# A change to a kernel

A Trainium2 kernel in raw Bass. Each change is traced through the code before it is run; then its result is given, and at the end why.

## The inputs

From the reference program:

~~~python
kernel_name = 'mk_decoder_postln_d1_seqx_r8_a6f1b9'
~~~

The reference program's inputs, by name, type and shape:

~~~text
x: float32 [4, 256, 512]
ctx_4096: float32 [4, 64, 512]
mask_1x1xSxS2_ff0: float32 [1, 1, 256, 64]
L0_attn_qkv_w: float32 [512, 1536]
L0_attn_qkv_b: float32 [1536]
L0_attn_out_w: float32 [512, 512]
L0_attn_out_b: float32 [512]
L0_xattn_q_proj_w: float32 [4096, 512]
L0_xattn_k_proj_w: float32 [1024, 512]
L0_xattn_v_proj_w: float32 [1024, 512]
L0_xattn_o_proj_w: float32 [512, 4096]
L0_xattn_q_norm_w: float32 [128]
L0_xattn_k_norm_w: float32 [128]
L0_ffn_gate_w: float32 [8, 512]
L0_ffn_base_w: float32 [512, 512]
L0_ffn_base_b: float32 [512]
L0_ffn_lora_A: float32 [8, 16, 512]
L0_ffn_lora_B: float32 [8, 512, 16]
~~~

## The kernel

This version passes the check below. Parts that the changes do not touch are left out, as marked.

~~~python
from contextlib import ExitStack
import concourse.bass as bass
from concourse import mybir
ALU = mybir.AluOpType
ACT = mybir.ActivationFunctionType
AX = mybir.AxisListType
F32 = mybir.dt.float32
F32R = mybir.dt.float32r
BF16 = mybir.dt.bfloat16
P = 128
B, SEQ, E = 4, 256, 512
NT = B * SEQ // P
KC = E // P
H, D = 32, 16
HQ = H // 4
NI = B * HQ
XH, XG, XD, XS = 32, 8, 128, 64
XR = XH // XG
NE, R = 8, 16
HB = P // 2
NM = SEQ // HB - 1
NC = 4 + NM
# ... lines 23 to 29 left out
def decoder_layer(nc, xT, x, ctxT, mask, wqkv, qkvb, wout, outb, wqT, wkT, wvT, woT, qn, kn,
                  gateT, baseT, baseb, loraAT, loraB, rope, ident, causal, order, out):
    with ExitStack() as ctx:
        base_at = 16512
        def at(name, kb, shape, dt):
            return nc.alloc_sbuf_tensor_at(name, shape, dt, offset=base_at + int(kb * KB))
        def sem(name):
            return ctx.enter_context(nc.semaphore(name))
        ps = ctx.enter_context(nc.psum_tensor("ps", [P, 8, 512], F32))
        KTx = at("KTx", 0, [P, XG, B * XS], F32)
# ... lines 40 to 46 stand in the diff
        mhalf = at("mhalf", c0 + 1.75, [P, 8], F32)
        orders = at("orders", c0 + 1.78125, [P, NE], F32)
        wqn = at("wqn", c0 + 1.8125, [P, 1], F32)
        wkn = at("wkn", c0 + 1.875, [P, 1], F32)
        wqk = at("wqk", c0 + 1.9375, [P, 1], F32)
        small = at("small", c0 + 2, [P, 256], F32)
        junk = at("junk", 207, [P, P], F32)
        ones = at("ones", 207.5, [P, 32], F32)
        ctxraw = at("ctxraw", 20, [P, KC, B * XS], F32)
# ... lines 56 to 59 left out
        ctxs = at("ctxs", 166, [P, 2, KC, B * XS], F32R)
        kvs = at("kvs", 174, [P, 2, 2, KC, 512], F32R)
        vx = at("vx", 20, [P, NI, 2, 4, D], F32)
# ... lines 63 to 75 left out
        att = at("att", 88, [P, NI, 2, 64], F32)
# ... lines 77 to 86 left out
        x1T = at("x1T", 40, [P, 2, KC, B * SEQ], F32R)
        wqs = at("wqs", 72, [P, XR, 2, KC, P], F32R)
        wxs = at("wxs", 88, [P, XR, 2, E], F32R)
        vwa = at("vwa", 104, [P, 2, 2, 2, E], F32R)
        vwb = at("vwb", 191, [P, 2, 2, 2, E], F32R)
# ... lines 92 to 98 stand in the diff
        wqraw = at("wqraw", 158, [P, XR, KC, P], F32)
        wxraw = at("wxraw", 166, [P, XR, E], F32)
        prob = at("prob", 174, [P, 2, 8, 2, XS], F32)
# ... lines 102 to 108 left out
        x2T = at("x2T", 40, [P, 2, KC, B * SEQ], F32R)
# ... lines 110 to 116 left out
        d_const, d_ctx, d_wo, d_f, d_crow, d_bias = map(
            sem, ("d_const", "d_ctx", "d_wo", "d_f", "d_crow", "d_bias"))
        d_stk = [sem(f"d_stk{b}") for b in range(B)]
        d_out, d_base = sem("d_out"), sem("d_base")
        d_kv = {n: sem(f"d_kv{n}") for n in range(1, 4)}
        d_ident = sem("d_ident")
        d_kv0 = [sem(f"d_kv0_{k}") for k in range(KC)]
        d_w = [sem(f"d_w{n}") for n in range(3)]
        d_x = [sem(f"d_x{n}") for n in range(2)]
        d_xres = [sem(f"d_xres{n}") for n in range(2)]
        d_wq = [sem(f"d_wq{n}") for n in range(XR)]
        d_wx = [sem(f"d_wx{n}") for n in range(XR)]
        consts_ready, dve_consts = sem("consts_ready"), sem("dve_consts")
        ctx_hi, ctx_lo, kv_hi, kv_lo = map(sem, ("ctx_hi", "ctx_lo", "kv_hi", "kv_lo"))
        k_mm, k_sq, k_ms, k_r, k_nat, k_tr, k_done = map(
            sem, ("k_mm", "k_sq", "k_ms", "k_r", "k_nat", "k_tr", "k_done"))
        v_mm, v_done = sem("v_mm"), sem("v_done")
        w_hi, w_lo, w0_hi, w0_lo = map(sem, ("w_hi", "w_lo", "w0_hi", "w0_lo"))
        x_hi, x_lo = sem("x_hi"), sem("x_lo")
        qkv_mm, qkv_free, rope_step, rope_done = map(sem, ("qkv_mm", "qkv_free", "rope_step", "rope_done"))
        crow_done, qk_tr, qk_raw, qk_hi, qk_lo = map(sem, ("crow_done", "qk_tr", "qk_raw", "qk_hi", "qk_lo"))
        s_mm, s_max, m_tr, m_sb, m_zero, t_mm, s_exp = map(
            sem, ("s_mm", "s_max", "m_tr", "m_sb", "m_zero", "t_mm", "s_exp"))
        v_ready, pv, ot_sb, ob_mm, o_rec, o_norm = map(
            sem, ("v_ready", "pv", "ot_sb", "ob_mm", "o_rec", "o_norm"))
        wo_hi, wo_lo, a_copy, a_tr, a_hi, a_lo, o_mm, o_res, o_sum = map(
            sem, ("wo_hi", "wo_lo", "a_copy", "a_tr", "a_hi", "a_lo", "o_mm", "o_res", "o_sum"))
        o_stat, o_ve, o_rstd, x1_done, x1_tr, x1_hi, x1_free = map(
# ... lines 145 to 151 stand in the diff
        vw_mm, vw_hi, vw_free, y_mm, y_add = map(sem, ("vw_mm", "vw_hi", "vw_free", "y_mm", "y_add"))
        b_hi, b_lo, f_stat, f_ve, f_rstd, f_x2, f_tr, f_hi, f_lo, f_bias = map(
            sem, ("b_hi", "b_lo", "f_stat", "f_ve", "f_rstd", "f_x2", "f_tr", "f_hi", "f_lo", "f_bias"))
        g_mm, g_sb, r_step, r_exp = map(sem, ("g_mm", "g_sb", "r_step", "r_exp"))
        l_low, l_tr, l_sb, l_mm, h_sum, h_stat, h_ve, h_rstd, h_out = map(
# ... lines 157 to 163 stand in the diff
        def heads(ap, n):
            return ap.rearrange("p (a b) -> p a b", a=n)
# ... lines 166 to 182 left out
        def const_of(par):
            first = 64 * par + 2 * D
            return slice(first, first + NC), first
        def rotated(t):
# ... lines 187 to 192 stand in the diff
            return (7, 4, 2, 3, 5, 6, 0, 1)[t]
        LOW_BANK = 1
        def last_bank(t):
            return (0, 1, 0, 1, 7, 4, 2, 3)[t]
        def summed(t):
            return 8 * (XG - 1) + t - 1
# ... lines 199 to 202 left out
        def col(first, t):
            return small[:, first + t:first + t + 1]
# ... lines 205 to 209 left out
        def _(sp):
# ... lines 211 to 221 left out
            for dst, src in ((identf[:], ident), (causf[:], causal), (wqn[:], qn), (wkn[:], kn)):
                sp.dma_start(dst, src).then_inc(d_ident, 16)
# ... lines 224 to 231 stand in the diff
                sp.wait_ge(x_hi, t - 1)
                sp.dma_start(xraw[:, t % 2], xT[t]).then_inc(d_x[t % 2], 16)
            def stack_rows(b, par, hp, group):
                rows = slice(D * (2 * hp + par), D * (2 * hp + par + 1))
                row = 64 * par + (0, D, 2 * D + NC)[group]
                pieces = (slice(0, 4, 2), slice(0, 4, 3), slice(1, 3))[group]
# ... lines 238 to 248 left out
            def const_rows(slot):
                for par in range(2):
                    own = slice(64 * par + 2 * D, 64 * par + 2 * D + NC)
# ... lines 252 to 277 left out
            for b in range(2, B):
# ... lines 279 to 283 left out
            sp.dma_start(outbs[:], outb.partition_broadcast(P)).then_inc(d_bias, 16)
# ... lines 285 to 287 left out
            for j in range(XR):
                sp.dma_start(wqraw[:, j], wqT[j]).then_inc(d_wq[j], 16)
            for j in range(XR):
                sp.dma_start(wxraw[:, j], woT[j]).then_inc(d_wx[j], 16)
            with sp.Fori(1, NT // 2) as u:
# ... lines 293 to 298 stand in the diff
            sp.dma_start(garaw[:, :, NE:], loraAT).then_inc(d_f, 16)
            sp.dma_start(lbs[:], loraB).then_inc(d_f, 16)
            def wq_load(g, j):
                sp.wait_ge(wq_lo, XR * g + j - (XR - 1))
                sp.wait_ge(wq_hi, XR * g + j - (XR - 1))
                sp.dma_start(wqraw[:, j], wqT[XR * g + j]).then_inc(d_wq[j], 16)
            def wx_load(g, j):
                sp.wait_ge(wx_lo, XR * g + j - (XR - 1))
                sp.wait_ge(wx_hi, XR * g + j - (XR - 1))
                sp.dma_start(wxraw[:, j], woT[XR * g + j]).then_inc(d_wx[j], 16)
            for j in range(XR):
                wq_load(1, j)
            with sp.Fori(2, XG) as g:
                for j in range(3):
                    wq_load(g, j)
                for j in range(XR):
# ... lines 315 to 318 left out
            sp.wait_ge(wq_lo, XR * XG)
            sp.wait_ge(wq_hi, XR * XG)
# ... lines 321 to 326 left out
        def _(pool):
            def minus(hi, lo, raw):
                return nc.gpsimd.tensor_tensor(lo, raw, hi.bitcast(F32), ALU.subtract)
            nc.gpsimd.memset(ones[:], 1.0).then_inc(consts_ready, 1)
# ... lines 331 to 353 left out
            nc.gpsimd.memset(vst[:], 1.0).then_inc(v_ready, 1)
            pool.wait_ge(v_ready, 1)
            pool.wait_ge(qkv_free, 3 * NT + 6)
            def v_copy(i):
# ... lines 358 to 361 left out
                nc.gpsimd.tensor_copy(vst[:, i % 2, :, :, 0:D], vx[:, i]).then_inc(v_ready, 1)
            def clear_shift(i):
                pool.wait_ge(t_mm, 4 * i + 4)
                pool.wait_ge(v_ready, i + 4)
# ... lines 366 to 394 left out
            def biased_residual(t):
                pool.wait_ge(d_xres[t % 2], 16 * (t // 2) + 16)
                nc.gpsimd.tensor_tensor(xres[:, t % 2], xres[:, t % 2], outbs[:], ALU.add).then_inc(o_res, 1)
# ... lines 398 to 411 left out
            def prob_of(j):
                return prob[:, j // 2, :, j % 2, :]
            def query_rms(h):
                pool.wait_ge(n_sb, h + 1)
# ... lines 416 to 425 stand in the diff
                                        ALU.subtract).then_inc(p_sub, 1)
            def over_sum(h, j):
                pool.wait_ge(p_rec, h + 1)
                nc.gpsimd.tensor_tensor(prob_of(j), prob_of(j), over(small[:, 104:112], XS),
                                        ALU.mult).then_inc(p_norm, 1)
# ... lines 431 to 433 left out
            def finish(g):
                h = XR * g + 3
# ... lines 436 to 439 left out
            def attend(g):
                h = XR * g
# ... lines 442 to 466 left out
            def last_attend():
# ... lines 468 to 491 left out
                over_sum(h + 3, 3)
# ... lines 493 to 498 stand in the diff
                for j in range(3):
# ... lines 500 to 510 left out
            with pool.Fori(2, XG - 1) as g:
                finish(g - 1)
                attend(g)
            finish(XG - 2)
# ... lines 515 to 518 left out
            def biased(t):
                pool.wait_ge(f_x2, t + 1)
                nc.gpsimd.tensor_tensor(yacc[:, t], basebs[:], x2c[:, t % 2], ALU.subtract).then_inc(f_bias, 1)
# ... lines 522 to 533 left out
        def _(act):
            def copy(dst, src):
                return nc.scalar.activation(dst, src, ACT.Copy)
# ... lines 537 to 542 left out
            def kv_high(n):
                for k in range(KC):
# ... lines 545 to 550 left out
                    copy(kvs[:, n % 2, 0, k], kvraw[:, n, k]).then_inc(kv_hi, 1)
            def key_squares(u):
                act.wait_ge(k_mm, u + 1)
                for g in range(4):
                    act.wait_ge(k_sq, 4 * u + g)
                    nc.scalar.activation(junk[:], ps[:, u, g * XD:(g + 1) * XD], ACT.Square,
                                         accum_out=small[:, 4 * u + g:4 * u + g + 1]).then_inc(k_sq, 1)
            def first_x_high(s):
                act.wait_ge(d_x[s], 16)
                copy(xs[:, s, 0], xraw[:, s]).then_inc(x_hi, 1)
            def w_high(n):
                act.wait_ge(d_w[n], 16)
                copy(ws[:, 0, n], wraw[:, n]).then_inc(w_hi, 1)
# ... lines 564 to 568 left out
            def value_out(v):
                act.wait_ge(v_mm, v + 1)
                copy(VTx[:, 2 * v:2 * v + 2], heads(ps[:, 6 + v % 2, :], 2)).then_inc(v_done, 1)
# ... lines 572 to 587 left out
            def qk_high(t, a):
# ... lines 589 to 591 left out
                copy(compact(t, 2 * a), heads(ps[:, turned_bank(t, a), :], 4)).then_inc(qk_hi, 1)
            def x_high(t):
                act.wait_ge(d_x[t % 2], 16 * (t // 2) + 16)
                act.wait_ge(qkv_mm, 3 * t - 3)
                copy(xs[:, t % 2, 0], xraw[:, t % 2]).then_inc(x_hi, 1)
# ... lines 597 to 615 left out
            def x1_parts(t):
                act.wait_ge(x1_tr, t + 1)
                copy(x1T[:, 0, :, t * P:(t + 1) * P], heads(ps[:, 6 + t % 2, :], 4)).then_inc(x1_hi, 1)
            def norm1(t):
                s = t % 2
                act.wait_ge(o_stat, 2 * t + 2)
                centred(x1d[:, s], ro[:, s], small[:, 140 + 2 * s:141 + 2 * s]).then_inc(o_cent, 1)
# ... lines 623 to 625 left out
            def const_rows(par):
                own, first = const_of(par)
# ... lines 628 to 637 left out
                for r in range(2):
                    head = first + 2 * par + r
                    for m in range(NM + 1):
                        seg = slice(m * HB, (m + 1) * HB)
                        at_ = 203 + NM * r + m
                        src = small[own, at_:at_ + 1] if m else identf[own, head:head + 1]
# ... lines 644 to 659 left out
            def qk_copy(t, a):
                act.wait_ge(qk_tr, 2 * t + a + 1)
                copy(qkraw[:, t - NT + 2, a], heads(ps[:, turned_bank(t, a), :], 4)).then_inc(qk_raw, 1)
# ... lines 663 to 690 left out
            act.wait_ge(pv, NI)
# ... lines 692 to 716 left out
            def q_parts(g, j, nh):
                act.wait_ge(q_mm, 8 * g + 2 * j + nh + 1)
                sl = slice(nh * 512, nh * 512 + 512)
                nc.scalar.activation(sq[:, j % 2, sl], ps[:, nh, :], ACT.Square)
# ... lines 721 to 730 stand in the diff
            def vw_high(g, n):
                act.wait_ge(vw_mm, 8 * g + n + 2)
                pair, head = n // 4, n % 4
                for d in range(2):
                    last = copy(vws(2 * pair + d)[XS * (head % 2):XS * (head % 2 + 1), 0, head // 2, :],
                                ps[XS * d:XS * (d + 1), 5 + n % 2, :])
                last.then_inc(vw_hi, 1)
            def exp_of(g, j):
                act.wait_ge(p_sub, XR * g + j + 1)
                p = prob[:, j // 2, :, j % 2, :]
                nc.scalar.activation(p, p, ACT.Exp).then_inc(p_exp, 1)
            def wx_high(g, j):
                act.wait_ge(d_wx[j], 16 * g + 16)
                act.wait_ge(vw_mm, 8 * g + 1)
                copy(wxs[:, j, 0], wxraw[:, j]).then_inc(wx_hi, 1)
            def z_high(g):
                act.wait_ge(vw_mm, 8 * g + 1)
                copy(vsp[:, 0], VTx[:, g, :]).then_inc(z_hi, 1)
            def first_group():
                keys_copy(0)
# ... lines 751 to 772 stand in the diff
                q_parts(g, 0, 0)
                xt_high(g - 1, 0)
                q_parts(g, 0, 1)
# ... lines 776 to 782 stand in the diff
                q_parts(g, 1, 1)
# ... lines 784 to 790 stand in the diff
                vw_high(g - 1, 4)
# ... lines 792 to 804 stand in the diff
                g, f = XG - 1, XG - 2
                def base_high(k):
                    copy(bases[:, 0, k], baseraw[:, k]).then_inc(b_hi, 1)
# ... lines 808 to 810 left out
                q_parts(g, 0, 1)
# ... lines 812 to 818 stand in the diff
                xt_high(f, 2)
                vw_high(f, 2)
                vw_high(f, 3)
# ... lines 822 to 828 stand in the diff
                vw_high(f, 6)
                vw_high(f, 7)
                wx_high(g, 0)
# ... lines 832 to 838 stand in the diff
                q_parts(g, 3, 1)
                act.wait_ge(d_f, 48)
                copy(gas[:, 0], garaw[:]).then_inc(b_hi, 1)
# ... lines 842 to 848 stand in the diff
                base_high(3)
# ... lines 850 to 868 left out
            def x2_parts(t):
                act.wait_ge(f_tr, t + 1)
                copy(x2T[:, 0, :, t * P:(t + 1) * P], heads(ps[:, x2_bank(t), :], 4)).then_inc(f_hi, 1)
            def gates_out(t):
                act.wait_ge(g_mm, t + 1)
                copy(gl[:, t], ps[:, gate_bank(t), 0:NE + P]).then_inc(g_sb, 1)
            def norm2(t):
                s = t % 2
                act.wait_ge(f_stat, 2 * t + 2)
                centred(x2d[:, s], yacc[:, t], small[:, 156 + 2 * s:157 + 2 * s]).then_inc(f_cent, 1)
# ... lines 879 to 892 left out
            for n in range(2):
                act.wait_ge(l_tr, n + 1)
                copy(lowT[:, 4 * n:4 * n + 4], heads(ps[:, LOW_BANK, :], 4)).then_inc(l_sb, 1)
            for t in range(NT):
                mean = 208 + 2 * (t % 4)
                act.wait_ge(h_stat, 2 * t + 2)
                centred(fout[:, t], fo[:, t % 4], small[:, mean:mean + 1]).then_inc(h_cent, 1)
                act.wait_ge(h_cent, t + 1)
                act.wait_ge(h_rstd, t + 1)
                scaled(fout[:, t], fout[:, t], small[:, 220 + t % 4:221 + t % 4]).then_inc(h_out, 1)
        @block.vector
        def _(dve):
            tt = nc.vector.tensor_tensor
            def high(hi, raw):
                return nc.vector.tensor_copy(hi, raw)
            def stats(src, at6, at2, step, n):
                nc.vector.bn_stats(small[:, at6:at6 + 6], src).then_inc(step, 1)
                dve.wait_ge(step, n + 1)
                dve.sem_inc(dve_passed, 1)
                nc.vector.bn_aggr(small[:, at2:at2 + 2], small[:, at6:at6 + 6]).then_inc(step, 1)
# ... lines 913 to 915 left out
            dve.sem_inc(xt_lo, 1)
# ... lines 917 to 920 left out
            def key_ms(u):
                dve.wait_ge(k_sq, 4 * u + 4)
                nc.vector.tensor_scalar(small[:, 16 + 4 * u:20 + 4 * u], small[:, 4 * u:4 * u + 4], 1.0 / XD, EPS,
                                        ALU.mult, ALU.add).then_inc(k_ms, 1)
            def key_scale(u):
                dve.wait_ge(k_r, u + 1)
                tt(heads(knat[:, u], 4), heads(ps[:, u, :], 4), over(small[:, 32 + 4 * u:36 + 4 * u], XD),
                   ALU.mult).then_inc(k_nat, 1)
# ... lines 929 to 938 left out
            def w_low(n):
                dve.wait_ge(w_hi, n)
                dve.wait_ge(d_w[n], 16)
                tt(ws[:, 1, n], wraw[:, n], ws[:, 0, n].bitcast(F32), ALU.subtract).then_inc(w_lo, 1)
            tt(ctxs[:, 1], ctxraw[:], ctxs[:, 0].bitcast(F32), ALU.subtract).then_inc(ctx_lo, 1)
# ... lines 944 to 960 left out
            for par in range(2):
                own, first = const_of(par)
# ... lines 963 to 992 left out
            def rotate(t, step):
# ... lines 994 to 997 left out
                if step < 2:
                    half = slice((1 - n) * D // 2, (2 - n) * D // 2)
                    own = slice(n * D // 2, (n + 1) * D // 2)
# ... lines 1001 to 1010 left out
            def value_rows(t):
                u, s = t // 2, t % 2
                dve.wait_ge(qkv_mm, 3 * t + 3)
                tt(vx[:, u * HQ:(u + 1) * HQ, s, :, 0:D],
                   ps[:, 3 * s + 2, :].rearrange("p (a j d) -> p a j d", a=HQ, j=4),
                   qkvbs[:, 2].rearrange("p (a j d) -> p a j d", a=HQ, j=4), ALU.add).then_inc(qkv_free, 1)
            def qk_low(t, a):
                dve.wait_ge(qk_hi, 2 * t + a + 1)
                tt(compact(t, 2 * a + 1), heads(ps[:, turned_bank(t, a), :], 4), compact(t, 2 * a).bitcast(F32),
                   ALU.subtract).then_inc(qk_lo, 1)
# ... lines 1021 to 1034 left out
            def ot_out(i):
# ... lines 1036 to 1038 left out
                nc.vector.tensor_copy(ot[:], ps[:, 7, 0:SEQ]).then_inc(ot_sb, 1)
            out_of = ps[:, 7, SEQ:].rearrange("p (h d) -> p h d", d=2 * D)
            def norm_out(i):
                dve.wait_ge(ob_mm, i + 1)
                nc.vector.reciprocal(small[:, 192:200], out_of[:, :, D]).then_inc(o_rec, 1)
                dve.wait_ge(o_rec, i + 1)
                tt(att[:, i].rearrange("p c (j d) -> p (c j) d", d=D), out_of[:, :, 0:D], over(small[:, 192:200], D),
                   ALU.mult).then_inc(o_norm, 1)
# ... lines 1047 to 1074 left out
            def x1_low(t):
                dve.wait_ge(x1_hi, t + 1)
                own = slice(t * P, (t + 1) * P)
                tt(x1T[:, 1, :, own], heads(ps[:, 6 + t % 2, :], 4), x1T[:, 0, :, own].bitcast(F32),
                   ALU.subtract).then_inc(x1_free, 1)
            def layer1a(t):
# ... lines 1081 to 1085 left out
                tt(ro[:, s], ps[:, s, :], xres[:, s], ALU.add).then_inc(o_sum, 1)
# ... lines 1087 to 1100 left out
            ot_out(NI - 1)
            a_low(3)
            norm_out(NI - 1)
# ... lines 1104 to 1114 left out
            def mean_square(g, j):
                dve.wait_ge(n_mm, XR * g + j + 1)
                nc.vector.transpose(nrow[:], ps[:, 3, 0:SEQ]).then_inc(n_tr, 1)
# ... lines 1118 to 1128 stand in the diff
                                        ).then_inc(p_max, 1)
            def row_sum(g, j):
                dve.wait_ge(p_exp, XR * g + j + 1)
                nc.vector.tensor_reduce(small[:, 96:104], prob[:, j // 2, :, j % 2, :], AX.X, ALU.add
                                        ).then_inc(p_sum, 1)
                dve.wait_ge(p_sum, XR * g + j + 1)
# ... lines 1135 to 1143 stand in the diff
                for d in range(2):
                    own = slice(XS * (head % 2), XS * (head % 2 + 1))
                    last = tt(vws(2 * pair + d)[own, 1, head // 2, :], ps[XS * d:XS * (d + 1), 5 + n % 2, :],
                              vws(2 * pair + d)[own, 0, head // 2, :].bitcast(F32), ALU.subtract)
                last.then_inc(vw_free, 1)
            def y_sum(g, b, c):
                dve.wait_ge(y_mm, 8 * g + 2 * b + c + 1)
                tt(yacc[:, 2 * b + c], yacc[:, 2 * b + c], ps[:, y_bank(c), :], ALU.subtract).then_inc(y_add, 1)
            def last_sum(t):
                dve.wait_ge(y_mm, 8 * (XG - 1) - 4 + t + 1)
                tt(yacc[:, t], yacc[:, t], ps[:, last_bank(t), :], ALU.subtract).then_inc(y_add, 1)
# ... lines 1155 to 1157 left out
            def first_wx_low(j):
                dve.wait_ge(wx_hi, j + 1)
                tt(wxs[:, j, 1], wxraw[:, j], wxs[:, j, 0].bitcast(F32), ALU.subtract).then_inc(wx_lo, 1)
            def first_z_low():
                dve.wait_ge(z_hi, 1)
                tt(vsp[:, 1], VTx[:, 0], vsp[:, 0].bitcast(F32), ALU.subtract).then_inc(z_lo, 1)
# ... lines 1164 to 1169 stand in the diff
                first_wx_low(0)
# ... lines 1171 to 1176 stand in the diff
                first_wx_low(2)
# ... lines 1178 to 1188 stand in the diff
                xt_low(g - 1, 0)
                row_max(g - 1, 3)
                row_sum(g - 1, 3)
# ... lines 1192 to 1197 stand in the diff
                xt_low(g - 1, 2)
                row_max(g, 0)
                vw_low(g - 1, 2)
                vw_low(g - 1, 3)
                xt_low(g - 1, 3)
# ... lines 1203 to 1208 stand in the diff
                row_max(g, 1)
                vw_low(g - 1, 4)
                vw_low(g - 1, 5)
                next_wq(g, 2)
# ... lines 1213 to 1218 stand in the diff
                row_max(g, 2)
                y_sum(g - 1, 1, 1)
# ... lines 1221 to 1226 stand in the diff
                y_sum(g - 1, 3, 0)
                y_sum(g - 1, 3, 1)
            def last_group():
                g, f = XG - 1, XG - 2
                xt_low(f, 0)
                row_max(f, 3)
# ... lines 1233 to 1238 stand in the diff
                row_max(g, 0)
                xt_low(f, 2)
                vw_low(f, 2)
                vw_low(f, 3)
# ... lines 1243 to 1248 stand in the diff
                row_max(g, 1)
                vw_low(f, 6)
                vw_low(f, 7)
# ... lines 1252 to 1263 stand in the diff
                row_max(g, 3)
# ... lines 1265 to 1291 left out
            def x2_low(t):
                dve.wait_ge(f_hi, t + 1)
                own = slice(t * P, (t + 1) * P)
# ... lines 1295 to 1333 left out
            for n in range(2):
                own = slice(4 * n, 4 * n + 4)
# ... lines 1336 to 1340 left out
            def layer3a(t):
# ... lines 1342 to 1345 left out
                tt(fo[:, t % 4], yacc[:, t], ps[:, f_bank(t), :], ALU.subtract).then_inc(h_sum, 1)
                dve.wait_ge(h_sum, t + 1)
                stats(fo[:, t % 4], 168 + 6 * (t % 2), mean_of(t), h_stat, 2 * t)
                nc.vector.tensor_scalar(small[:, 216 + t % 4:217 + t % 4], small[:, mean_of(t) + 1:mean_of(t) + 2], EPS,
                                        None, ALU.add).then_inc(h_ve, 1)
# ... lines 1351 to 1353 left out
        def _(pe):
            mm = nc.tensor.matmul
# ... lines 1356 to 1360 left out
            def turn(dst, src):
                return nc.tensor.transpose(dst, src, identf[:])
# ... lines 1363 to 1380 left out
            for v in range(4):
# ... lines 1382 to 1384 left out
                for g in range(2):
                    own = slice((2 * (v % 2) + g) * XD, (2 * (v % 2) + g + 1) * XD)
# ... lines 1387 to 1462 left out
            def natural(i, c):
# ... lines 1464 to 1479 left out
                for par in range(2):
                    for t in range(2):
                        blk = slice(t * HB, (t + 1) * HB)
                        own = slice(c * P + t * HB, c * P + (t + 1) * HB)
# ... lines 1484 to 1491 left out
            def turned(i, kc):
# ... lines 1493 to 1504 left out
                for par in range(2):
                    for t in range(2):
                        blk = slice(t * HB, (t + 1) * HB)
                        own = slice(kc * P + t * HB, kc * P + (t + 1) * HB)
# ... lines 1509 to 1511 left out
            def values(i):
                pe.wait_ge(s_exp, 4 * i + 4)
                pe.wait_ge(v_ready, i + 2)
# ... lines 1515 to 1572 left out
            def queries(g, j, nh):
                pe.wait_ge(wq_lo, XR * g + j + 1)
# ... lines 1575 to 1578 left out
            turn_out(NI - 1)
# ... lines 1580 to 1593 left out
            turn_x1(NT - 1)
# ... lines 1595 to 1623 stand in the diff
                    pe.wait_ge(xt_lo, 4 * g + k + 1)
                    if k == 0:
                        pe.wait_ge(y_add, 8 * g + 2)
                else:
                    pe.wait_ge(q_free, 8 * XG + 2)
                    if k >= 2:
                        pe.wait_ge(xt_lo, 4 * g + k)
                for q in range(4):
                    t = 4 * (k % 2) + q
                    last = turn(ps[:, bank, q * P:(q + 1) * P],
                                prob[:, k // 2, t].rearrange("p h k -> p (h k)"))
                last.then_inc(xt_mm, 1)
            def values_out(g, n):
                pe.wait_ge(z_lo, g + 1)
                pe.wait_ge(wx_lo, XR * g + n % 4 + 1)
# ... lines 1639 to 1643 left out
            def outputs(g, b, c):
                pe.wait_ge(xt_lo, 4 * g + 5)
# ... lines 1646 to 1648 left out
                for i, (p, a, w) in enumerate(n):
                    last = mm(ps[:, y_bank(c), :], pT[:, a, p, 2 * b + c, :], vws(b)[:, w, p, :],
                              start=i == 0, stop=i == 5)
                last.then_inc(y_mm, 1)
            def last_outputs(g, t):
                pe.wait_ge(xt_lo, 4 * g + 5)
                pe.wait_ge(vw_free, 8 * g + 4 * (t // 4) + 6)
                held = t >= NT // 2
                if g == XG - 2:
# ... lines 1658 to 1664 stand in the diff
                ends = g == XG - 1
                for i, (p, a, w) in enumerate(n):
                    last = mm(ps[:, last_bank(t), :], pT[:, a, p, t, :], vws(t // 2)[:, w, p, :],
                              start=i == 0 and not (held and ends), stop=i == 5 and ends)
                if ends:
                    last.then_inc(y_mm, 1)
            def first_group():
                queries(0, 0, 1)
                for j in range(3):
# ... lines 1674 to 1684 stand in the diff
                turn_probs(g - 1, 1)
# ... lines 1686 to 1692 stand in the diff
                values_out(g - 1, 3)
                turn_probs(g - 1, 3)
# ... lines 1695 to 1701 stand in the diff
                values_out(g - 1, 5)
                queries(g, 3, 0)
                outputs(g - 1, 1, 0)
# ... lines 1705 to 1717 stand in the diff
                turn_probs(g, 0)
                queries(g + 1, 0, 1)
            def last_group():
                g, f = XG - 1, XG - 2
                turn_probs(f, 1)
                queries(g, 1, 0)
# ... lines 1724 to 1730 stand in the diff
                values_out(f, 3)
                turn_probs(f, 3)
                queries(g, 2, 0)
# ... lines 1734 to 1762 stand in the diff
                turn_probs(g, 3, 1)
                values_out(g, 5)
                last_outputs(g, 0)
                values_out(g, 6)
                last_outputs(g, 1)
                values_out(g, 7)
                last_outputs(g, 2)
                last_outputs(g, 3)
# ... lines 1771 to 1773 left out
            with pe.Fori(1, XG - 1) as g:
# ... lines 1775 to 1804 left out
            def lora(t):
                pe.wait_ge(l_sb, t // 4 + 1)
                mm(ps[:, f_bank(t), :], lowT[:, t], lbs[:], start=False, stop=True).then_inc(l_mm, 1)
# ... lines 1808 to 1844 left out
def tables(np):
# ... lines 1846 to 1849 left out
    rope = np.stack([np.concatenate([cos, cos], -1), np.concatenate([-sin, sin], -1)], 1)
    rope = rope.reshape(2, P, 2, D).transpose(1, 0, 2, 3)
# ... lines 1852 to 1889 left out
~~~

## The check

Each version is built for the chip and then run in the instruction-level simulator with its race detector on. The run must end, and the outputs must be finite and agree with the reference within bounds. A version can fail by a data race, a semaphore race, a deadlock, NaN or inf, wrong values, a read of memory that it has not written, or a refusal by the build. The simulator fills memory that was never written with NaN and refuses most reads of bytes that still belong to an earlier tile.

## Change 1, to the kernel above

~~~diff
--- before.py
+++ after.py
@@ -40,7 +40,6 @@
         VTx = at("VTx", 8, [P, XG, B * XS], F32)
         c0 = 16
         identf = at("identf", c0, [P, P], F32)
-        maskx = at("maskx", c0 + 0.5, [P, 2, XS], F32)
         causb = at("causb", c0 + 1, [P, P], BF16)
         diagb = at("diagb", c0 + 1.25, [P, P], BF16)
         ropes = at("ropes", c0 + 1.5, [P, 2, 2, D], F32)
@@ -92,7 +91,7 @@
         pT = at("pT", 120, [P, 2, 2, 8, P], F32R)
         vsp = at("vsp", 136, [P, 2, B * XS], F32R)
         nrow = at("nrow", 138, [P, SEQ], F32)
-        sT = at("sT", 20, [P, 2, SEQ], F32)
+        maskx = at("maskx", 20, [P, NT, XS], F32)
         keyc = at("keyc", 22, [P, B * XS], F32)
         qT = at("qT", 142, [P, 2, B * SEQ], F32)
         sq = at("sq", 150, [P, 2, B * SEQ], F32)
@@ -145,7 +144,7 @@
             sem, ("o_stat", "o_ve", "o_rstd", "x1_done", "x1_tr", "x1_hi", "x1_free"))
         wq_hi, wq_lo, wx_hi, wx_lo = map(sem, ("wq_hi", "wq_lo", "wx_hi", "wx_lo"))
         q_mm, q_free, n_mm, n_tr, sx_mm = map(sem, ("q_mm", "q_free", "n_mm", "n_tr", "sx_mm"))
-        st_sb, st_tr, key_sb = sem("st_sb"), sem("st_tr"), sem("key_sb")
+        st_sb, key_sb = sem("st_sb"), sem("key_sb")
         n_sb, n_r, p_scaled, p_masked, p_max, p_sub, p_exp, p_sum, p_rec, p_norm = map(
             sem, ("n_sb", "n_r", "p_scaled", "p_masked", "p_max", "p_sub", "p_exp", "p_sum", "p_rec", "p_norm"))
         xt_mm, xt_hi, xt_lo, z_hi, z_lo = map(sem, ("xt_mm", "xt_hi", "xt_lo", "z_hi", "z_lo"))
@@ -157,7 +156,7 @@
             sem, ("l_low", "l_tr", "l_sb", "l_mm", "h_sum", "h_stat", "h_ve", "h_rstd", "h_out"))
         o_cent, f_cent, h_cent, neg_bias = map(sem, ("o_cent", "f_cent", "h_cent", "neg_bias"))
         dve_passed = sem("dve_passed")
-        NCONST, NIDENT = 4, 4
+        NCONST, NIDENT = 3, 4
         NSTK = 24 * 16
         def over(ap, n):
             return ap.unsqueeze(len(ap.shape)).broadcast_to([*ap.shape, n])
@@ -187,6 +186,10 @@
             return qlast if t == NT - 1 else qrot
         def top_of(i, c):
             return small[:, 112 + 8 * (i % 2) + 4 * c:116 + 8 * (i % 2) + 4 * c]
+        def token_blocks(a, k):
+            return pT[:, a, k // 2].rearrange("p (b c) (q j) -> p c q b j", c=2, q=4)[:, k % 2]
+        def four_blocks(bank):
+            return ps[:, bank, :].rearrange("p (q b j) -> p q b j", q=4, b=B)
         def vws(b):
             return (vwa, vwb)[b // 2][:, b % 2]
         def f_bank(t):
@@ -224,8 +227,7 @@
             w_load(1)
             sp.dma_start(qkvbs[:].rearrange("p a b -> p (a b)"), qkvb.partition_broadcast(P)).then_inc(d_const, 16)
             w_load(2)
-            for dst, src in ((ropes[:], rope), (maskx[:], mask.rearrange("(c p) k -> p c k", p=P)),
-                             (orders[:], order.partition_broadcast(P))):
+            for dst, src in ((ropes[:], rope), (orders[:], order.partition_broadcast(P))):
                 sp.dma_start(dst, src).then_inc(d_const, 16)
             def x_load(t):
                 sp.wait_ge(x_lo, t - 1)
@@ -293,6 +295,10 @@
                 for s in range(2):
                     sp.wait_ge(o_sum, 2 * u + s - 1)
                     sp.dma_start(xres[:, s], x[2 * u + s]).then_inc(d_xres[s], 16)
+            sp.wait_ge(v_ready, NI + 1)
+            for b in range(B):
+                sp.dma_start(maskx[32 * b:32 * (b + 1)], mask.rearrange("(n j) k -> j n k", j=32)
+                             ).then_inc(d_const, 16)
             sp.wait_ge(o_mm, NT)
             sp.dma_start(basebs[:], baseb.partition_broadcast(P)).then_inc(d_bias, 16)
             sp.dma_start(garaw[:, :, 0:NE], gateT).then_inc(d_f, 16)
@@ -416,10 +422,8 @@
                 nc.gpsimd.tensor_tensor(small[:, 80:88], small[:, 72:80], mhalf[:], ALU.pow).then_inc(n_r, 1)
             def add_mask(h, j):
                 p = prob_of(j)
-                m = maskx[:].unsqueeze(1).broadcast_to([P, B, 2, XS])
                 pool.wait_ge(p_scaled, h + 1)
-                nc.gpsimd.tensor_tensor(p.rearrange("p (b c) k -> p b c k", b=B),
-                                        p.rearrange("p (b c) k -> p b c k", b=B), m, ALU.add).then_inc(p_masked, 1)
+                nc.gpsimd.tensor_tensor(p, p, maskx[:], ALU.add).then_inc(p_masked, 1)
             def less_max(h, j):
                 pool.wait_ge(p_max, h + 1)
                 nc.gpsimd.tensor_tensor(prob_of(j), prob_of(j), over(small[:, 88:96], XS),
@@ -493,6 +497,7 @@
                 for k in range(KC):
                     base_low(k)
             def first_attend():
+                pool.wait_ge(d_const, 16 * (NCONST + B))
                 wq_low(4, 0)
                 query_rms(0)
                 add_mask(0, 0)
@@ -721,10 +726,7 @@
                 copy(qT[:, j % 2, sl], ps[:, nh, :]).then_inc(q_free, 1)
             def xt_high(g, k, bank=4):
                 act.wait_ge(xt_mm, 4 * g + k + 1)
-                copy(pT[:, 0, k // 2, 4 * (k % 2):4 * (k % 2) + 4, :], heads(ps[:, bank, :], 4)).then_inc(xt_hi, 1)
-            def scores_copy(g, j):
-                act.wait_ge(sx_mm, XR * g + j + 1)
-                copy(sT[:].rearrange("p a k -> p (a k)"), ps[:, 2, :]).then_inc(st_sb, 1)
+                copy(token_blocks(0, k), four_blocks(bank)).then_inc(xt_hi, 1)
             def keys_copy(g):
                 act.wait_ge(sx_mm, XR * g)
                 copy(keyc[:], KTx[:, g, :]).then_inc(key_sb, 1)
@@ -751,22 +753,18 @@
                 q_parts(0, 0, 0)
                 q_parts(0, 0, 1)
                 q_parts(0, 1, 0)
-                scores_copy(0, 0)
                 q_parts(0, 1, 1)
                 wx_high(0, 0)
                 wx_high(0, 1)
                 q_parts(0, 2, 0)
                 exp_of(0, 0)
-                scores_copy(0, 1)
                 q_parts(0, 2, 1)
                 wx_high(0, 2)
                 wx_high(0, 3)
                 z_high(0)
                 q_parts(0, 3, 0)
                 exp_of(0, 1)
-                scores_copy(0, 2)
                 q_parts(0, 3, 1)
-                scores_copy(0, 3)
                 exp_of(0, 2)
             def group(g):
                 keys_copy(g)
@@ -776,7 +774,6 @@
                 exp_of(g - 1, 3)
                 q_parts(g, 1, 0)
                 xt_high(g - 1, 1)
-                scores_copy(g, 0)
                 vw_high(g - 1, 0)
                 vw_high(g - 1, 1)
                 xt_high(g - 1, 2)
@@ -784,7 +781,6 @@
                 vw_high(g - 1, 2)
                 vw_high(g - 1, 3)
                 xt_high(g - 1, 3)
-                scores_copy(g, 1)
                 exp_of(g, 0)
                 q_parts(g, 2, 0)
                 q_parts(g, 2, 1)
@@ -792,13 +788,11 @@
                 vw_high(g - 1, 5)
                 exp_of(g, 1)
                 q_parts(g, 3, 0)
-                scores_copy(g, 2)
                 vw_high(g - 1, 6)
                 vw_high(g - 1, 7)
                 for j in range(XR):
                     wx_high(g, j)
                 q_parts(g, 3, 1)
-                scores_copy(g, 3)
                 z_high(g)
                 exp_of(g, 2)
             def last_group():
@@ -812,7 +806,6 @@
                 xt_high(f, 1)
                 exp_of(f, 3)
                 q_parts(g, 1, 0)
-                scores_copy(g, 0)
                 vw_high(f, 0)
                 vw_high(f, 1)
                 q_parts(g, 1, 1)
@@ -822,7 +815,6 @@
                 xt_high(f, 3)
                 exp_of(g, 0)
                 q_parts(g, 2, 0)
-                scores_copy(g, 1)
                 vw_high(f, 4)
                 vw_high(f, 5)
                 q_parts(g, 2, 1)
@@ -832,7 +824,6 @@
                 wx_high(g, 1)
                 exp_of(g, 1)
                 q_parts(g, 3, 0)
-                scores_copy(g, 2)
                 z_high(g)
                 wx_high(g, 2)
                 wx_high(g, 3)
@@ -842,7 +833,6 @@
                 act.wait_ge(d_base, 16)
                 act.wait_ge(q_mm, 8 * XG)
                 base_high(0)
-                scores_copy(g, 3)
                 exp_of(g, 2)
                 base_high(1)
                 base_high(2)
@@ -1118,11 +1108,15 @@
                 dve.wait_ge(n_tr, XR * g + j + 1)
                 sums = nrow[:].rearrange("p (n e) -> p n e", e=32)[:, :, 0]
                 nc.vector.tensor_scalar(small[:, 72:80], sums, 1.0 / XD, EPS, ALU.mult, ALU.add).then_inc(n_sb, 1)
+            def turn_scores(g, j):
+                dve.wait_ge(sx_mm, XR * g + j + 1)
+                nc.vector.transpose(prob[:, j // 2, :, j % 2, :].rearrange("p t (a i) -> p a t i", a=2),
+                                    ps[:, 2, :].rearrange("p (a t i) -> p a t i", a=2, t=NT)).then_inc(st_sb, 1)
             def scores_out(g, j):
-                dve.wait_ge(st_tr, XR * g + j + 1)
+                dve.wait_ge(st_sb, XR * g + j + 1)
                 dve.wait_ge(n_r, XR * g + j + 1)
-                tt(prob[:, j // 2, :, j % 2, :], heads(ps[:, 2, :], 8), over(small[:, 80:88], XS), ALU.mult
-                   ).then_inc(p_scaled, 1)
+                p = prob[:, j // 2, :, j % 2, :]
+                tt(p, p, over(small[:, 80:88], XS), ALU.mult).then_inc(p_scaled, 1)
             def row_max(g, j):
                 dve.wait_ge(p_masked, XR * g + j + 1)
                 nc.vector.tensor_reduce(small[:, 88:96], prob[:, j // 2, :, j % 2, :], AX.X, ALU.max
@@ -1135,9 +1129,8 @@
                 nc.vector.reciprocal(small[:, 104:112], small[:, 96:104]).then_inc(p_rec, 1)
             def xt_low(g, k, bank=4):
                 dve.wait_ge(xt_hi, 4 * g + k + 1)
-                own = slice(4 * (k % 2), 4 * (k % 2) + 4)
-                tt(pT[:, 1, k // 2, own, :], heads(ps[:, bank, :], 4), pT[:, 0, k // 2, own, :].bitcast(F32),
-                   ALU.subtract).then_inc(xt_lo, 1)
+                tt(token_blocks(1, k), four_blocks(bank), token_blocks(0, k).bitcast(F32), ALU.subtract
+                   ).then_inc(xt_lo, 1)
             def vw_low(g, n):
                 dve.wait_ge(vw_hi, 8 * g + n + 1)
                 pair, head = n // 4, n % 4
@@ -1164,6 +1157,7 @@
             def first_group():
                 next_wq(0, 0)
                 mean_square(0, 0)
+                turn_scores(0, 0)
                 scores_out(0, 0)
                 row_max(0, 0)
                 next_wq(0, 1)
@@ -1171,6 +1165,7 @@
                 row_sum(0, 0)
                 first_wx_low(1)
                 mean_square(0, 1)
+                turn_scores(0, 1)
                 scores_out(0, 1)
                 row_max(0, 1)
                 next_wq(0, 2)
@@ -1178,11 +1173,13 @@
                 row_sum(0, 1)
                 first_wx_low(3)
                 mean_square(0, 2)
+                turn_scores(0, 2)
                 scores_out(0, 2)
                 first_z_low()
                 row_max(0, 2)
                 next_wq(0, 3)
                 mean_square(0, 3)
+                turn_scores(0, 3)
                 row_sum(0, 2)
                 scores_out(0, 3)
             def group(g):
@@ -1192,6 +1189,7 @@
                 next_wq(g, 0)
                 xt_low(g - 1, 1)
                 mean_square(g, 0)
+                turn_scores(g, 0)
                 vw_low(g - 1, 0)
                 vw_low(g - 1, 1)
                 scores_out(g, 0)
@@ -1203,6 +1201,7 @@
                 next_wq(g, 1)
                 row_sum(g, 0)
                 mean_square(g, 1)
+                turn_scores(g, 1)
                 y_sum(g - 1, 0, 0)
                 scores_out(g, 1)
                 y_sum(g - 1, 0, 1)
@@ -1213,6 +1212,7 @@
                 row_sum(g, 1)
                 y_sum(g - 1, 1, 0)
                 mean_square(g, 2)
+                turn_scores(g, 2)
                 vw_low(g - 1, 6)
                 vw_low(g - 1, 7)
                 scores_out(g, 2)
@@ -1221,6 +1221,7 @@
                 next_wq(g, 3)
                 y_sum(g - 1, 2, 0)
                 mean_square(g, 3)
+                turn_scores(g, 3)
                 y_sum(g - 1, 2, 1)
                 row_sum(g, 2)
                 scores_out(g, 3)
@@ -1233,6 +1234,7 @@
                 xt_low(f, 1)
                 row_sum(f, 3)
                 mean_square(g, 0)
+                turn_scores(g, 0)
                 vw_low(f, 0)
                 scores_out(g, 0)
                 vw_low(f, 1)
@@ -1243,6 +1245,7 @@
                 xt_low(f, 3)
                 row_sum(g, 0)
                 mean_square(g, 1)
+                turn_scores(g, 1)
                 vw_low(f, 4)
                 scores_out(g, 1)
                 vw_low(f, 5)
@@ -1252,12 +1255,14 @@
                 row_sum(g, 1)
                 y_sum(f, 0, 0)
                 mean_square(g, 2)
+                turn_scores(g, 2)
                 scores_out(g, 2)
                 row_max(g, 2)
                 y_sum(f, 0, 1)
                 row_sum(g, 2)
                 y_sum(f, 1, 0)
                 mean_square(g, 3)
+                turn_scores(g, 3)
                 y_sum(f, 1, 1)
                 scores_out(g, 3)
                 vw_low(g, 0)
@@ -1595,29 +1600,18 @@
             def norms_scores(g, j):
                 h = XR * g + j
                 pe.wait_ge(q_free, 8 * g + 2 * j + 4)
-                pe.wait_ge(p_scaled, h)
+                pe.wait_ge(st_sb, h)
                 pe.wait_ge(key_sb, g + 1)
-                squares = sq[:, j % 2].rearrange("p (n t) -> p n t", t=P)
-                for q in range(4):
-                    own = slice(32 * q, 32 * (q + 1))
-                    last = mm(ps[own, 3, 0:SEQ].rearrange("p (n t) -> p n t", t=32), ones[:], squares[:, :, own],
+                for b in range(B):
+                    last = mm(ps[32 * b:32 * (b + 1), 3, 0:SEQ], ones[:], sq[:, j % 2, b * SEQ:(b + 1) * SEQ],
                               start=True, stop=True)
                 last.then_inc(n_mm, 1)
-                for pair in range(2):
-                    for d in range(2):
-                        b = 2 * pair + d
-                        last = mm(ps[XS * d:XS * (d + 1), 2, pair * SEQ:(pair + 1) * SEQ],
-                                  keyc[:, b * XS:(b + 1) * XS], qT[:, j % 2, b * SEQ:(b + 1) * SEQ],
-                                  start=True, stop=True)
+                for a in range(2):
+                    for b in range(B):
+                        keys = slice(b * XS + 32 * a, b * XS + 32 * (a + 1))
+                        last = mm(ps[32 * b:32 * (b + 1), 2, a * SEQ:(a + 1) * SEQ], keyc[:, keys],
+                                  qT[:, j % 2, b * SEQ:(b + 1) * SEQ], start=True, stop=True)
                 last.then_inc(sx_mm, 1)
-            def turn_scores(g, j):
-                h = XR * g + j
-                pe.wait_ge(st_sb, h + 1)
-                natural_ = ps[:, 2, :].rearrange("p (a d c k) -> p a d c k", a=2, d=2, c=2)
-                for pair in range(2):
-                    for c in range(2):
-                        last = turn(natural_[:, pair, :, c, :], sT[:, pair, c * P:(c + 1) * P])
-                last.then_inc(st_tr, 1)
             def turn_probs(g, k, bank=4):
                 pe.wait_ge(p_norm, XR * g + 2 * (k // 2) + 2)
                 if bank == 4:
@@ -1658,7 +1652,7 @@
                     if t < 6:
                         pe.wait_ge(y_add, 8 * g + t + 1)
                     else:
-                        pe.wait_ge(p_scaled, XR * XG)
+                        pe.wait_ge(st_sb, XR * XG)
                 elif 2 <= t < 4:
                     pe.wait_ge(y_add, summed(t - 2))
                 n = [(p, a, w) for p in range(2) for a, w in PASSES]
@@ -1674,11 +1668,9 @@
                     queries(0, j + 1, 0)
                     norms_scores(0, j)
                     queries(0, j + 1, 1)
-                    turn_scores(0, j)
                 queries(1, 0, 0)
                 norms_scores(0, 3)
                 turn_probs(0, 0)
-                turn_scores(0, 3)
                 queries(1, 0, 1)
             def group(g):
                 queries(g, 1, 0)
@@ -1686,7 +1678,6 @@
                 norms_scores(g, 0)
                 values_out(g - 1, 0)
                 values_out(g - 1, 1)
-                turn_scores(g, 0)
                 turn_probs(g - 1, 2)
                 queries(g, 1, 1)
                 values_out(g - 1, 2)
@@ -1695,7 +1686,6 @@
                 norms_scores(g, 1)
                 queries(g, 2, 0)
                 outputs(g - 1, 0, 0)
-                turn_scores(g, 1)
                 queries(g, 2, 1)
                 outputs(g - 1, 0, 1)
                 values_out(g - 1, 4)
@@ -1705,13 +1695,11 @@
                 norms_scores(g, 2)
                 values_out(g - 1, 6)
                 values_out(g - 1, 7)
-                turn_scores(g, 2)
                 queries(g, 3, 1)
                 outputs(g - 1, 1, 1)
                 outputs(g - 1, 2, 0)
                 norms_scores(g, 3)
                 outputs(g - 1, 2, 1)
-                turn_scores(g, 3)
                 outputs(g - 1, 3, 0)
                 outputs(g - 1, 3, 1)
                 queries(g + 1, 0, 0)
@@ -1724,7 +1712,6 @@
                 norms_scores(g, 0)
                 values_out(f, 0)
                 values_out(f, 1)
-                turn_scores(g, 0)
                 queries(g, 1, 1)
                 turn_probs(f, 2)
                 values_out(f, 2)
@@ -1734,29 +1721,26 @@
                 norms_scores(g, 1)
                 values_out(f, 4)
                 values_out(f, 5)
-                turn_scores(g, 1)
                 queries(g, 2, 1)
                 values_out(f, 6)
                 values_out(f, 7)
                 queries(g, 3, 0)
                 norms_scores(g, 2)
                 outputs(f, 0, 0)
-                turn_scores(g, 2)
                 queries(g, 3, 1)
                 outputs(f, 0, 1)
                 norms_scores(g, 3)
                 outputs(f, 1, 0)
-                turn_scores(g, 3)
                 outputs(f, 1, 1)
                 values_out(g, 0)
                 values_out(g, 1)
                 last_outputs(f, 4)
                 last_outputs(f, 5)
                 values_out(g, 2)
+                last_outputs(f, 6)
+                last_outputs(f, 7)
                 values_out(g, 3)
                 turn_probs(g, 0, 0)
-                last_outputs(f, 6)
-                last_outputs(f, 7)
                 turn_probs(g, 1, 1)
                 values_out(g, 4)
                 turn_probs(g, 2, 0)
~~~

### Trace

1. Hunks in diff order.
- `maskx` moves from `c0 + 0.5` ([P, 2, XS]) to 20 KB as [P, NT, XS], on the old `sT` bytes.
- `st_tr` goes; `NCONST` falls from 4 to 3.
- `token_blocks` and `four_blocks` are new views of `pT` and a bank.
- SP drops the early mask load and adds four loads after `v_ready`.
- Pool: `add_mask` uses plain operands; `first_attend` waits on `d_const`.
- ACT: `xt_high` uses the views; every `scores_copy` goes.
- DVE: new `turn_scores` transposes bank 2 into `prob` and raises `st_sb`; `scores_out` works in place; `xt_low` uses the views.
- PE: `norms_scores` has new quadrants and waits `st_sb`; PE `turn_scores` goes; `last_outputs` waits `st_sb`; `last_outputs(f, 6)` and `(f, 7)` move up.

2. Mask bytes. `maskx` is 8 * 64 * 4 = 2048 B, 20 to 22 KB; `keyc` starts at 22. Does the load overwrite live `vx` (32 * 2 * 4 * 16 * 4 = 16 KB from 20)? The load follows `sp.wait_ge(v_ready, NI + 1)`, i.e. 33. The memset gives 1 and each `v_copy(i)` gives 1, so 33 means all 32 copies out of `vx` have completed. `ctxraw` is older still. Other tiles at 20 KB in omitted declarations cannot be tested here.

3. Mask shape. The old rearrange shows mask as [256, 64]; `"(n j) k -> j n k"`, j=32, gives [32, 8, 64], equal to `maskx[32 * b:32 * (b + 1)]`. Partition 32b + j, block n holds token 32n + j.

4. `d_const` count. Printed loads are `qkvb`, `rope` and `order`: 48 = 16 * 3. Four mask loads reach 112, and Pool waits `16 * (NCONST + B)` = 112, the full total, so no partial DMA can satisfy it. Can a 48 wait be met by the mask increments? The mask loads follow all `v_copy`, which depend on QKV results biased by `qkvbs`. The waits at 48 are left out, so they are not decided here. Pool's wait cannot starve: SP needs only `o_sum` up to 6 and `v_ready` 33, both earlier phases.

5. Score layout. For b=1, a=1: keys 96..127 of `keyc`, output `ps[32:64, 2, 256:512]`, [32, 256]. The transpose takes in[32b+i, a, 32t+jj] to prob[32b+jj, t, 32a+i]. Both operands have shape [P, 2, 8, 32] and are fp32, the 32-block form the Trainium skill's VectorE page gives, and the source is a PSUM read, which VectorE may do. The result is token 32t+jj of batch b, matching the mask. The norms: `ps[32b.., 3, 0:256]` holds identical rows, and the transposed column 0 of each block gives token 32t+jj. They agree.

6. Does the second `start=True` in bank 2 harm the first half? For quadrant b, a=0 fills columns 0..255 and a=1 fills 256..511. The Trainium skill's PSUM page says `first_mm` clears bits, not data, and each half is a single complete matmul. Data of a=0 stays.

7. Reuse of banks 2 and 3. `norms_scores` waits `st_sb >= h`. Trip h=0 waits 0; h=1 waits for `turn_scores(0, 0)`; h=31 waits for 31. `turn_scores` is bank 2's only reader. Bank 3's reader in `mean_square` precedes it on DVE, which itself waits `n_tr`. Both banks are free.

8. `prob` is now written before `n_r`. Are earlier readers finished? `turn_scores(g, 0)` writes pair 0, read by `turn_probs(g-1, 0)` and `(g-1, 1)`. DVE has already run `xt_low(g-1, 1)`, whose `xt_hi` implies ACT saw that `xt_mm`. For j=2, `xt_low(g-1, 3)` precedes `turn_scores(g, 1)`. In the last group `xt_low(f, 1)` and `xt_low(f, 3)` stand in the same places. In-place scaling waits `st_sb >= XR * g + j + 1`, a semaphore being one of the cures the VectorE page gives for a stale read between dependent ops. Pool then waits `p_scaled`.

9. ACT lost its `sx_mm` waits with `scores_copy`. Can `q_parts(0, 2, 0)` overwrite `sq[0]` and `qT[0]` while `norms_scores(0, 0)` reads? It waits `q_mm` of `queries(0, 2, 0)`, issued in PE's j=1 trip, after `norms_scores(0, 0)`. The TensorE page says matmuls complete in program order. Later: `queries(g, 2, 0)` follows `norms_scores(g, 1)`; `queries(g, 0, 0)` follows `norms_scores(g-1, 3)`; in the first group `queries(1, 0, 0)` follows `norms_scores(0, 2)`. `keys_copy(g)` keeps its `sx_mm >= XR * g`. Ordered.

10. Probability layout. `turn_probs` puts prob block t = 4(k%2)+q into bank columns 128q + 32b + j. `four_blocks` reads q, b, j; `token_blocks` writes tile 2b + k%2, column 32q + j. The token is 128(k%2)+32q+j: right tile and column. Shapes are [P, 4, 4, 32] on both sides, with one PSUM input for `xt_low`. `outputs` waits `xt_lo` 4g+5. The printed early `dve.sem_inc(xt_lo, 1)` makes that all four k.

11. `pT` reuse. k=0 now writes tiles 0, 2, 4, 6 rather than 0..3. In ordinary trips `turn_probs(g, 0)` waits `y_add, 8 * g + 2`; whether that counts an initial 2 is in omitted lines, but `turn_probs(g, 0)` also follows `outputs(g-1, 3, 1)` on PE, so `xt_mm` implies those reads ended. In the last group `last_outputs(f, 6)` reads tile 6. It and `(f, 7)` now precede `turn_probs(g, 0, 0)`, so `xt_mm` again implies completion. The move closes the hazard the new layout would create.

12. Does that move hang? `last_outputs(f, 6)` needs `st_sb >= 32`, i.e. `turn_scores(7, 3)`. Before it DVE needs `row_sum(g, 2)`, `y_sum(f, 1, 0)` and `n_mm` of head 31; their PE producers `outputs(f, 1, 0)` and `norms_scores(g, 3)` are already issued. ACT's `exp_of(g, 2)` needs Pool and `q_parts`, not later PE work. `vw_free` concerns group f, whose `vw_low(f, 7)` is earlier on DVE. Banks 2 and 3 (`last_bank(6)`, `(7)`) have no reader of the old norms and scores after that `st_sb`. `vw_high(g, 4)` onward writes `vwb` only after `values_out(g, 4)`, which follows both moved calls. No cycle appears.

13. Weighing. Layouts agree end to end, and the lost waits are covered by PE order or `st_sb`. The riskiest new access is `xt_high(g, 0)` writing tile 6 in the last group, closed by `last_outputs(f, 6)` standing before `turn_probs(g, 0, 0)`. Remaining doubt lies in omitted `d_const` waits and tiles sharing 20 KB. The forecast is that the version should pass.

Verdict before the run: it passes the check (chance of passing: 83 in 100).

### Result

The version passed the check. It also gave the right result on a Trainium2 chip.

## Why change 1 passed

A near version failed with a data race:

~~~text
RaceCondition: Single-core race (core 0)
WRITE(pT_100) without proper synchronization with prior op READ(pT_100) which is PE instruction #3854, but this WRITE is only synchronized with PE instructions through #3852.
Prior Instruction I-7036 :  PE Matmult out=[dt.float32@ps_set+1024:[[4096, 128], [1, 512]]] in=[dt.float32r@vwb_99_set+3072:[[4096, 128], [1, 512]], dt.float32r@pT_100_set+768:[[4096, 128], [1, 128]]] start_tensor_calc=False stop_tensor_calc=False tile_size=(128, 128) tile_position=(0, 0) 
[cut]
~~~

From that version to this one:

~~~diff
--- before.py
+++ after.py
@@ -1653,5 +1653,5 @@
                         pe.wait_ge(y_add, 8 * g + t + 1)
                     else:
-                        pe.wait_ge(p_scaled, XR * XG)
+                        pe.wait_ge(st_sb, XR * XG)
                 elif 2 <= t < 4:
                     pe.wait_ge(y_add, summed(t - 2))
@@ -1738,8 +1738,8 @@
                 last_outputs(f, 5)
                 values_out(g, 2)
+                last_outputs(f, 6)
+                last_outputs(f, 7)
                 values_out(g, 3)
                 turn_probs(g, 0, 0)
-                last_outputs(f, 6)
-                last_outputs(f, 7)
                 turn_probs(g, 1, 1)
                 values_out(g, 4)
~~~

The rule comes from the code. `token_blocks(a, k)` spreads each `turn_probs` result over alternate `pT` tiles: k=0 now writes tiles 0, 2, 4, 6, where the old `xt_high` wrote 0 to 3. In the last group, `xt_high(g, 0)` waits only `xt_mm`, raised by `turn_probs(g, 0, 0)`, so every PE read of group f's tile 6 must come before that turn. This version puts `last_outputs(f, 6)` and `last_outputs(f, 7)` ahead of it. The Trainium skill's TensorE page says matmuls complete in program order, so `xt_mm` covers those reads.

The near version issued both after the turn. Its message names a read of `pT_100_set+768`: with 128 elements per tile that is tile 6, a=0, p=0. The output `ps_set+1024` is bank 2, which is `last_bank(6)`, and `vwb_99_set+3072` is `vws(3)` with w=1. With only group f's call still followed by a `pT` write, the reader is `last_outputs(f, 6)`. The writer is not named; it is likely ACT's `xt_high(g, 0)`. Its sync through PE #3852, short of #3854, fits a wait on the turn.

The old order was safe in the earlier kernel because k=0 left tile 6 alone there. The other differing line, `pe.wait_ge(st_sb, XR * XG)`, does not order `pT`; its separate effect is not run.

The trace in hindsight. Step 11 decided it: it saw that k=0 now reaches tile 6 and that the moved calls close the hazard.

Step 9 is false in one place: "`queries(g, 2, 0)` follows `norms_scores(g, 1)`". In `last_group` that query is issued before `norms_scores(g, 1)`. The order actually needed, after `norms_scores(g, 0)`, holds there, so the conclusion stands.

Steps 2 and 4 left open the other tiles at 20 KB and the `d_const` waits at 48, both in left-out lines; the simulator pass settles them for the checker. Step 11 left the initial `y_add` count open but did not rest on it.

To carry over. When a change alters which tiles a producer writes, list for each tile its last old reader, and check that the semaphore the producer waits on is raised after that reader, above all in a peeled last group whose issue order differs from the loop.
